# A change to a kernel

A Trainium2 kernel in raw Bass. Each change is traced through the code before it is run; then its result is given, and at the end why.

## The inputs

From the reference program:

~~~python
kernel_name = 'mk_seq_preln_d1_jaxref_r8_f59ed2'
_drawn_inputs = setup_inputs
def setup_inputs(seed: int=0):
    np.random.seed(seed)
    _w = jnp.asarray
    def _L0_attn_setup():
        import jax, jax.numpy as jnp
        import numpy as np
        NUM_HEADS = 16
        def _stablemax3_s(x):
            pos = 1.0 + x * (1.0 + 0.5 * x * (1.0 + x / 3.0))
            neg = 1.0 / (1.0 - x * (1.0 - 0.5 * x * (1.0 - x / 3.0)))
            return jnp.where(x >= 0, pos, neg)
        def stablemax3(logits, axis=-1):
            logits = logits - jnp.max(logits, axis=axis, keepdims=True)
            s = _stablemax3_s(logits)
            return s / jnp.sum(s, axis=axis, keepdims=True)
        key = jax.random.key(seed)
        k1, k2, k3 = jax.random.split(key, 3)
        B, S, D = (2, 256, 128)
        x = jax.random.normal(k1, (B, S, D), dtype=jnp.float32)
        w_qkv = jax.random.normal(k2, (3 * D, D), dtype=jnp.float32) * 0.02
        w_out = jax.random.normal(k3, (D, D), dtype=jnp.float32) * 0.02
        b_out = jnp.zeros((D,), dtype=jnp.float32)
        return {'x': x, 'w_qkv': w_qkv, 'w_out': w_out, 'b_out': b_out}
    _L0_attn_in = _L0_attn_setup()
    def _L0_ffn_setup():
        import jax, jax.numpy as jnp
        import numpy as np
        B, S, D, F, E, K = (4, 256, 128, 512, 4, 2)
        key = jax.random.key(seed)
        k = jax.random.split(key, 6)
        x = jax.random.normal(k[0], (B, S, D), jnp.float32)
        router_w = jax.random.normal(k[1], (D, E), jnp.float32) * D ** (-0.5)
        router_b = jnp.zeros((E,), jnp.float32)
        w1 = jax.random.normal(k[2], (E, D, F), jnp.float32) * 0.02
        w3 = jax.random.normal(k[3], (E, D, F), jnp.float32) * 0.02
        w2 = jax.random.normal(k[4], (E, F, D), jnp.float32) * 0.02
        return {'x': x, 'router_w': router_w, 'router_b': router_b, 'w1': w1, 'w3': w3, 'w2': w2}
    _L0_ffn_in = _L0_ffn_setup()
    _d = {'L0_attn_x': _L0_attn_in['x'], 'L0_attn_w_qkv': _L0_attn_in['w_qkv'], 'L0_attn_w_out': _L0_attn_in['w_out'], 'L0_attn_b_out': _L0_attn_in['b_out'], 'L0_ffn_router_w': _L0_ffn_in['router_w'], 'L0_ffn_router_b': _L0_ffn_in['router_b'], 'L0_ffn_w1': _L0_ffn_in['w1'], 'L0_ffn_w3': _L0_ffn_in['w3'], 'L0_ffn_w2': _L0_ffn_in['w2']}
    _x0 = _d['L0_attn_x']
    _d['L0_attn_x'] = jax.random.normal(jax.random.fold_in(jax.random.key(seed), 1), (32, 256, 128), dtype=_x0.dtype)
    del _x0
    return _d
def setup_inputs(seed=0):
    import zlib
    import numpy as np
    out = dict(_drawn_inputs(seed))
    spreads = {'L0_attn_b_out': (0.0, 0.1), 'L0_ffn_router_b': (0.0, 0.8)}
    factors = {'L0_attn_w_qkv': 8.0,
     'L0_attn_w_out': 8.0,
     'L0_ffn_router_w': 8.0,
     'L0_ffn_w1': 6.373,
     'L0_ffn_w3': 6.343,
     'L0_ffn_w2': 6.352}
    for name, (base, spread) in spreads.items():
        noise = np.random.default_rng([zlib.crc32(name.encode()), seed]).standard_normal(out[name].shape)
        drawn = base * np.exp(spread * noise) if base else spread * noise
        out[name] = jnp.asarray(drawn.astype(out[name].dtype))
    for name, factor in factors.items():
        out[name] = (out[name] * factor).astype(out[name].dtype)
    return out
~~~

## The kernel

This version passes the check below. Parts that the changes do not touch are left out, as marked.

~~~python
import concourse.bass as bass
from concourse import mybir
from contextlib import ExitStack
def attention_then_experts_kernel(nc: bass.Bass, x: bass.AP, w_qkv: bass.AP, w_out: bass.AP, b_out: bass.AP,
                                  router_w: bass.AP, router_b: bass.AP, w1: bass.AP, w3: bass.AP, w2: bass.AP,
                                  out: bass.AP):
    F32 = mybir.dt.float32
    F32R = mybir.dt.float32r
    ALU = mybir.AluOpType
    ACT = mybir.ActivationFunctionType
    AX = mybir.AxisListType
    B, S, D = x.shape
    E, _, F = w1.shape
    H = 16
# ... lines 15 to 17 left out
    C = S // 128
    G = H // 4
    FB = F // 128
    NB = E * FB
    U = G * C
    TILE = 32
    TERMS = 4
    HALF = 32
    MROW = 2 * HALF
    ROWS = MROW + 2
    GP = H // 2
# ... lines 29 to 34 left out
    with ctx:
        def sb(name, shape, dt=F32):
            return ctx.enter_context(nc.sbuf_tensor(name, shape, dt))
        def sem(name):
            return ctx.enter_context(nc.semaphore(name))
        ident = sb("ident", [128, 128])
# ... lines 41 to 49 left out
        earlier = sb("earlier", [128, E, E])
# ... lines 51 to 56 left out
        qk = sb("qk", [128, 2 * S])
        qk_split = sb("qk_split", [128, 2, 2, S], F32R)
        q_tile = sb("q_tile", [128, G, S], F32R)
        k_tile = sb("k_tile", [128, G, S], F32R)
        k_stack = [sb(f"k_stack{i}", [128, GP, S], F32R) for i in range(2)]
        q_pad = [sb(f"q_pad{i}", [128, GP, 2, S], F32R) for i in range(2)]
        v_pad = [sb(f"v_pad{i}", [128, C, H, 48]) for i in range(2)]
        mx = sb("mx", [128, H, C])
        m_split = sb("m_split", [64, 128], F32R)
# ... lines 66 to 77 left out
        mean_var = sb("mean_var", [128, 2 * C, 2])
        eps_all = sb("eps_all", [128, 2 * C])
# ... lines 80 to 83 left out
        ln_var = sb("ln_var", [128, 2 * C])
        rstd0 = sb("rstd0", [128, 2 * C])
# ... lines 86 to 105 left out
        sc = ctx.enter_context(nc.psum_tensor("sc", [128, 2, 4 * S], F32))
        banks = ctx.enter_context(nc.psum_tensor("banks", [128, 3, 2 * S], F32))
        up_b, up_a = banks[:, 0, :], banks[:, 1, :]
        pv = banks[:, 2, :].rearrange("p (a t) -> p a t", a=2)
        spare = banks[:, 1:3, :].rearrange("p a t -> p (a t)")
        router_out = up_b[:, C * D:C * D + C * E].rearrange("p (c e) -> p c e", c=C)
        misc = ctx.enter_context(nc.psum_tensor("misc", [128, 512], F32))
        late_sets = ((up_a, up_b), (sc[:, 0, 0:2 * S], sc[:, 0, 2 * S:4 * S]), (sc[:, 1, 0:2 * S], sc[:, 1, 2 * S:4 * S]))
        late_router = banks[:, 2, C * D:C * D + C * E].rearrange("p (c e) -> p c e", c=C)
        b_bank = [banks[:, 2, :] if u in (3, 5, 7) else up_b for u in range(UP)]
        score_buf = [(sc[:, 0, :], sc[:, 1, :], spare)[u % 3] for u in range(U)]
        def qk_out_of(m):
# ... lines 118 to 125 stand in the diff
        ld_w1 = sem("ld_w1")
        ld_w3 = sem("ld_w3")
        ld_experts = sem("ld_experts")
# ... lines 129 to 131 left out
        blank = [sem(f"blank{i}") for i in range(2)]
# ... lines 133 to 139 left out
        agg_ok = sem("agg_ok")
        var_ok = sem("var_ok")
        lnv_ok = sem("lnv_ok")
        rstd0_ok = sem("rstd0_ok")
        newton_step = sem("newton_step")
        rstd_ok = sem("rstd_ok")
        xn_ok = sem("xn_ok")
        xn2_ok = sem("xn2_ok")
        xnT_full = sem("xnT_full")
# ... lines 149 to 152 left out
        qk_full = sem("qk_full")
        qk_out = sem("qk_out")
        qk_hi_ok = sem("qk_hi_ok")
        qk_ok = sem("qk_ok")
        v_full = sem("v_full")
        v_ok = sem("v_ok")
        qk_stored = sem("qk_stored")
        stacked = [sem(f"stacked{i}") for i in range(2)]
# ... lines 161 to 166 stand in the diff
        first_tiled = [sem(f"first_tiled{i}") for i in range(2)]
        m_stacked = [sem(f"m_stacked{i}") for i in range(2)]
        w_full = sem("w_full")
# ... lines 170 to 206 left out
        STORED = 16 * 3
        TILED = 16 * 2
        FIRST_TILED = 16 * 2 * TERMS
        STACKED = 16 * 3
# ... lines 211 to 214 left out
        def has(i, off):
            return not isinstance(i, int) or 0 <= no(i, off) < B
        def after(eng, s, count):
            if not isinstance(count, int) or count > 0:
                eng.wait_ge(s, count)
# ... lines 220 to 244 left out
        def blank_stacks(eng, par):
            if par == 0:
                eng.wait_ge(xn_ok, 1)
            eng.memset(k_stack[par][:].bitcast(F32), 1.0).then_inc(blank[par], 1)
            eng.memset(q_pad[par][:].bitcast(F32), 0.0).then_inc(blank[par], 1)
        def tile_group(tile, r, g):
            return tile[r::TERMS, g, :].bitcast(F32)
        def group_part(part, g):
            return qk_split[TILE * g:TILE * (g + 1), part % 2, part // 2, :].bitcast(F32)
        def store_queries(eng):
            for k in range(2):
                eng.dma_start(scratch[0][:, 2 * k:2 * k + 2, :],
                              qk_split[:, 0, k, :].unsqueeze(1).to_broadcast([128, 2, S]).bitcast(F32)).then_inc(qk_stored, 16)
        def store_keys(eng):
            both = qk_split[:, 1, :, :].rearrange("p a t -> p (a t)")
            eng.dma_start(scratch[1].rearrange("e (u a) t -> e u (a t)", u=2),
                          both.unsqueeze(1).to_broadcast([128, 2, 2 * S]).bitcast(F32)).then_inc(qk_stored, 16)
        def tile_part(of):
            return scratch[of].rearrange("(g e) r t -> (e r) g t", g=G)
# ... lines 264 to 267 left out
        def load_stack(eng, par):
            eng.dma_start(k_stack[par][0:MROW, :, :].bitcast(F32), stack_part()).then_inc(stacked[par], 16)
        def load_pad(eng, par):
            for j in range(2):
                eng.dma_start(q_pad[par][HALF * j:HALF * (j + 1), :, j, :].bitcast(F32),
                              pad_part(j)).then_inc(stacked[par], 16)
        block = ctx.enter_context(nc.Block())
        @block.sync
        def _(sp):
# ... lines 277 to 293 left out
            def first_half(i, off):
# ... lines 295 to 304 left out
                if has(i, off + 1):
# ... lines 306 to 308 left out
                    if isinstance(i, int) and n == 0:
                        sp.wait_ge(first_tiled[1], TILED)
                    store_keys(sp)
                    if isinstance(i, int) and n == -1:
                        for r, part in enumerate((1, 3, 1, 3)):
                            sp.dma_start(tile_group(k_tile, r, 0), group_part(part, 0)).then_inc(first_tiled[0], 16)
# ... lines 315 to 321 left out
                if has(i, off + 1):
                    sp.wait_ge(qk_stored, stored_qk)
                    after(sp, s_full, scored)
                    if isinstance(i, int) and n == -1:
                        sp.dma_start(k_tile[:, 1:G, :].bitcast(F32), tile_part(1)[:, 1:G, :]).then_inc(first_tiled[1], 16)
                    else:
                        sp.dma_start(k_tile[:].bitcast(F32), tile_part(1)).then_inc(tiled, 16)
                        sp.dma_start(q_tile[:].bitcast(F32), tile_part(0)).then_inc(tiled, 16)
                    after(sp, w_full, w_used)
                    if isinstance(i, int) and 0 <= n + 1 < 2:
                        sp.wait_ge(blank[par], 2)
                    if not (isinstance(i, int) and n == -1):
                        load_stack(sp, par)
                    load_pad(sp, par)
                if isinstance(i, int) and n == 1:
                    sp.dma_start(w2_sb[:], w2.rearrange("e (c p) d -> p (e c) d", p=128)).then_inc(ld_experts, 16)
# ... lines 338 to 343 stand in the diff
                added, out_at = value(n - 1), address((n - 2) * S * D)
                gates_at, gates_read = value(GATE * n), value(16 * (n - 1))
                xn_used, x_from = value(n + 3), address((n + 3) * S * D)
                if has(i, off + 3):
                    sp.wait_ge(xn_ok, xn_used)
# ... lines 349 to 357 stand in the diff
                    sp.dma_start(batch_at(out, out_at), y_acc[par][:]).then_inc(stored[par], 16)
                if has(i, off - 1) and not (isinstance(i, int) and n == B - 1):
                    par = (off - 1) % 2
# ... lines 361 to 372 left out
        def _(pool):
            nc.gpsimd.memset(ident[:], 0.0).then_inc(consts_ok, 1)
# ... lines 375 to 391 left out
            def low_weights(k, lo, hi):
                pool.wait_ge(w_hi_ok, k + 1)
                nc.gpsimd.tensor_tensor(lo[:].rearrange("p e f -> p (e f)"),
                                        hid[:, NB // 2 * k:NB // 2 * (k + 1), :].rearrange("p n t -> p (n t)"),
                                        hi[:].rearrange("p e f -> p (e f)").bitcast(F32),
                                        ALU.subtract).then_inc(split_ok, 1)
            def first_half(i, off):
                if has(i, off + 1) and not (isinstance(i, int) and no(i, off) == -1):
                    m = no(i, off) + 1
                    pool.wait_ge(qk_out, m)
                    after(pool, qk_stored, STORED * m)
                    if isinstance(i, int) and m == 1:
                        pool.wait_ge(first_tiled[0], FIRST_TILED)
                    whole = qk[:].rearrange("p (s t) -> p s t", s=2)
                    nc.gpsimd.tensor_tensor(qk_split[:, :, 0, :], whole, zero[:].unsqueeze(2).to_broadcast([128, 2, S]),
                                            ALU.add).then_inc(qk_hi_ok, 1)
                    pool.wait_ge(qk_hi_ok, m + 1)
                    nc.gpsimd.tensor_tensor(qk_split[:, :, 1, :], whole, qk_split[:, :, 0, :].bitcast(F32),
                                            ALU.subtract).then_inc(qk_ok, 1)
                if isinstance(i, int) and no(i, off) == 0:
                    low_weights(0, w1_lo, w1_hi)
                if isinstance(i, int) and no(i, off) == 1:
                    low_weights(1, w3_lo, w3_hi)
                    pool.wait_ge(proj_ok, 4)
                    nc.gpsimd.tensor_tensor(proj_hi[:].rearrange("p s d -> p (s d)"),
                                            proj_T[:, 0:2, :].rearrange("p s d -> p (s d)"),
                                            zero[:].to_broadcast([128, 2 * D]), ALU.add).then_inc(proj_split_ok, 1)
                    pool.wait_ge(proj_split_ok, 1)
                    nc.gpsimd.tensor_tensor(proj_lo[:].rearrange("p s d -> p (s d)"),
                                            proj_T[:, 0:2, :].rearrange("p s d -> p (s d)"),
                                            proj_hi[:].rearrange("p s d -> p (s d)").bitcast(F32),
                                            ALU.subtract).then_inc(proj_split_ok, 1)
# ... lines 424 to 428 left out
            def second_half(i, off):
                lo, hi = (0 if has(i, off - 1) else C), (2 * C if has(i, off + 2) else C)
                if lo < hi:
# ... lines 432 to 436 left out
                    pool.wait_ge(agg_ok, k + 1)
                    nc.gpsimd.tensor_tensor(var_eps[:, s], mean_var[:, s, 1], eps_all[:, s], ALU.add).then_inc(var_ok, 1)
# ... lines 439 to 441 left out
                    pool.wait_ge(rstd0_ok, k + 1)
                    nc.gpsimd.tensor_tensor(newton[:, s], rstd0[:, s], rstd0[:, s], ALU.mult).then_inc(newton_step, 1)
# ... lines 444 to 453 left out
                    nc.gpsimd.tensor_tensor(rstd[:, s], rstd0[:, s], newton[:, s], ALU.mult).then_inc(rstd_ok, 1)
# ... lines 455 to 466 left out
                if has(i, off - 1):
# ... lines 468 to 470 left out
                    nc.gpsimd.tensor_tensor(xn2_hi[:], xn2_T[:], zero[:].to_broadcast([128, S]),
                                            ALU.add).then_inc(xn2_hi_ok, 1)
                    pool.wait_ge(xn2_hi_ok, m + 1)
                    nc.gpsimd.tensor_tensor(xn2_lo[:], xn2_T[:], xn2_hi[:].bitcast(F32),
                                            ALU.subtract).then_inc(xn2_lo_ok, 1)
                    if settled(no(i, off)) and has(i, off + 2):
# ... lines 477 to 479 left out
                        nc.gpsimd.tensor_tensor(xn_split[:, 0, :], xn_T[:], zero[:].to_broadcast([128, S]),
                                                ALU.add).then_inc(xn_hi_ok, 1)
                        pool.wait_ge(xn_hi_ok, n - 1)
                        nc.gpsimd.tensor_tensor(xn_split[:, 1, :], xn_T[:], xn_split[:, 0, :].bitcast(F32),
                                                ALU.subtract).then_inc(xn_lo_ok, 1)
# ... lines 485 to 488 left out
                    nc.gpsimd.tensor_tensor(above[:].rearrange("p c i j -> p (c i j)"),
                                            above[:].rearrange("p c i j -> p (c i j)"),
                                            equal[:].rearrange("p c i j -> p (c i j)"),
                                            ALU.add).then_inc(rank_step, 1)
                    j, step = E // 2, 2
                    while j:
                        pool.wait_ge(rank_step, RANK * m + step)
                        dst = above[:, :, :, 0:j] if j > 1 else rank[:].unsqueeze(3)
                        nc.gpsimd.tensor_tensor(dst, above[:, :, :, 0:j], above[:, :, :, j:2 * j],
                                                ALU.add).then_inc(rank_step, 1)
# ... lines 499 to 501 left out
                if has(i, off):
# ... lines 503 to 505 left out
                    nc.gpsimd.tensor_tensor(x_resb[:], x_res[:], b_out_all[:].unsqueeze(1).to_broadcast([128, C, D]),
                                            ALU.add).then_inc(xres_ok, 1)
            def drain():
                m, k, s = B - 1, B + 2, slice(0, C)
                pool.wait_ge(agg_ok, k + 1)
                nc.gpsimd.tensor_tensor(var_eps[:, s], mean_var[:, s, 1], eps_all[:, s], ALU.add).then_inc(var_ok, 1)
                pool.wait_ge(var_ok, k + 1)
                nc.gpsimd.tensor_tensor(half_var[:, s], var_eps[:, s], minus_half[:, s], ALU.mult).then_inc(newton_step, 1)
                pool.wait_ge(rstd0_ok, k + 1)
                nc.gpsimd.tensor_tensor(newton[:, s], rstd0[:, s], rstd0[:, s], ALU.mult).then_inc(newton_step, 1)
# ... lines 516 to 518 left out
                nc.gpsimd.tensor_tensor(newton[:, s], newton[:, s], three_halves[:, s], ALU.add).then_inc(newton_step, 1)
                pool.wait_ge(newton_step, 4 * k + 4)
                nc.gpsimd.tensor_tensor(rstd[:, s], rstd0[:, s], newton[:, s], ALU.mult).then_inc(rstd_ok, 1)
# ... lines 522 to 526 left out
                nc.gpsimd.tensor_tensor(above[:].rearrange("p c i j -> p (c i j)"),
                                        above[:].rearrange("p c i j -> p (c i j)"),
                                        equal[:].rearrange("p c i j -> p (c i j)"), ALU.add).then_inc(rank_step, 1)
                j, step = E // 2, 2
                while j:
                    pool.wait_ge(rank_step, RANK * m + step)
                    dst = above[:, :, :, 0:j] if j > 1 else rank[:].unsqueeze(3)
                    nc.gpsimd.tensor_tensor(dst, above[:, :, :, 0:j], above[:, :, :, j:2 * j],
                                            ALU.add).then_inc(rank_step, 1)
                    j, step = j // 2, step + 1
            over_batches(pool, first_half, second_half)
# ... lines 538 to 543 stand in the diff
                    act.preload_act_table_set("silu_and_others")
                def square(u):
                    if not has(i, off):
                        return
                    k = U * n + u
# ... lines 549 to 552 left out
                def silu(u):
                    if not has(i, off - 2):
                        return
                    k = UP * (n - 2) + u
# ... lines 557 to 572 stand in the diff
                        act.wait_ge(consts_v, 3 + 2 * par)
                    act.wait_ge(v_full, m + 1)
# ... lines 575 to 580 stand in the diff
                    nc.scalar.copy(o_T[:], pv).then_inc(o_ok, 1)
                def attention_T_copied():
                    m = n - 1
                    act.wait_ge(attnT_full, m + 1)
                    after(act, res_full, m)
                    nc.scalar.copy(attn_T[:], misc[:, 0:S]).then_inc(attnT_ok, 1)
# ... lines 587 to 589 left out
                if settled(n):
                    if has(i, off + 1):
                        values_copied()
                    silu(1)
                    values_T_copied()
                    square(2)
                    silu(2)
                    square(3)
                    silu(3)
                    square(4)
                    silu(4)
                    square(5)
                    silu(5)
                    square(6)
                    attention_T_copied()
                    silu(6)
                    square(7)
                    silu(7)
                    return
                if early:
# ... lines 610 to 616 stand in the diff
                silu(1)
                if not early:
                    square(2)
                silu(2)
                if not early:
                    square(3)
                silu(3)
                if not early:
                    square(4)
                silu(4)
# ... lines 627 to 631 left out
                silu(5)
# ... lines 633 to 637 left out
            def second_half(i, off):
# ... lines 639 to 641 left out
                def high_weights(k, hi):
                    nc.scalar.copy(hi[:].rearrange("p e f -> p (e f)"),
                                   hid[:, NB // 2 * k:NB // 2 * (k + 1), :].rearrange("p n t -> p (n t)")
                                   ).then_inc(w_hi_ok, 1)
                def log_of(g):
                    act.wait_ge(poly_ok, U * n + C * (g + 1))
                    nc.scalar.activation(poly[:, C * g:C * (g + 1), :], poly[:, C * g:C * (g + 1), :], ACT.Ln,
                                         bias=2.0).then_inc(ln_ok, 1)
                def weights_of(g):
                    act.wait_ge(ln_ok, G * n + g + 1)
                    nc.scalar.activation(poly[:, C * g:C * (g + 1), :], poly[:, C * g:C * (g + 1), :], ACT.Exp,
                                         scale=-1.0).then_inc(p_ok, 1)
                if has(i, off):
                    log_of(0)
# ... lines 656 to 669 stand in the diff
                    nc.scalar.dma_start(hid[:, NB // 2:NB, :].rearrange("p (e k) t -> p e (k t)", e=E),
                                        w3.rearrange("e d f -> d e f")).then_inc(ld_w3, 16)
                if isinstance(i, int) and n == -1:
                    act.wait_ge(ld_w1, 16)
# ... lines 674 to 679 stand in the diff
                    log_of(2)
                    weights_of(0)
                    weights_of(1)
# ... lines 683 to 685 left out
                for g in range(G):
                    if settled(n):
                        break
                    if has(i, off) and g < G - 1:
# ... lines 690 to 692 left out
                if has(i, off - 1):
# ... lines 694 to 696 left out
                    nc.scalar.activation(exp_l[:], shifted[:], ACT.Exp).then_inc(exp_ok, 1)
            def drain():
                def silu(m, u):
                    k = UP * m + u
                    act.wait_ge(a_full, k + 1)
                    after(act, hid_ok, k - 1 if u > 1 else k - u)
                    nc.scalar.activation(silu_a[:, u % 2, :], late_set(m, u)[0], ACT.Silu).then_inc(silu_ok, 1)
                m, k, s = B - 1, B + 2, slice(0, C)
                act.preload_act_table_set("silu_and_others")
                act.wait_ge(pv_full, G * B)
                act.wait_ge(oq_full, B - 1)
                nc.scalar.copy(o_T[:], pv).then_inc(o_ok, 1)
# ... lines 709 to 712 left out
                nc.scalar.copy(attn_T[:], misc[:, 0:S]).then_inc(attnT_ok, 1)
# ... lines 714 to 717 left out
                nc.scalar.activation(ln_var[:, s], var_eps[:, s], ACT.Ln).then_inc(lnv_ok, 1)
                act.wait_ge(lnv_ok, k + 1)
                act.wait_ge(rstd_ok, k)
                nc.scalar.activation(rstd0[:, s], ln_var[:, s], ACT.Exp, scale=-0.5).then_inc(rstd0_ok, 1)
# ... lines 722 to 729 left out
                nc.scalar.activation(exp_l[:], shifted[:], ACT.Exp).then_inc(exp_ok, 1)
# ... lines 731 to 735 left out
        def _(dve):
# ... lines 737 to 751 left out
            def attention_added(i, off):
# ... lines 753 to 757 left out
                nc.vector.tensor_tensor(y_acc[par][:].rearrange("p c d -> p (c d)"), misc[:, 0:C * D],
                                        x_resb[:].rearrange("p c d -> p (c d)"), ALU.add).then_inc(y_ok, C)
# ... lines 760 to 825 left out
            def second_half(i, off):
                n = no(i, off)
                def router_T():
# ... lines 829 to 832 left out
                    nc.vector.tensor_copy(xn2_T[:], misc[:, 0:S]).then_inc(xn2_out, 1)
                lo, hi = (0 if has(i, off - 1) else C), (2 * C if has(i, off + 2) else C)
# ... lines 835 to 841 left out
                def means():
# ... lines 843 to 845 left out
                    last.then_inc(agg_ok, 1)
# ... lines 847 to 850 left out
                def scores_max(u):
                    dve.wait_ge(s_full, U * (n + 1) + u + 1)
                    by_row = mx[:].rearrange("p (g j) c -> p j c g", j=2)
                    nc.vector.tensor_reduce(by_row[:, :, :, u], score_buf[u].rearrange("p (j c t) -> p j c t", j=2, c=C),
                                            AX.X, ALU.min, negate=True).then_inc(s_used, 1)
                def queries_and_keys_copied():
                    m = n + 2
                    dve.wait_ge(qk_full, m + 1)
                    if isinstance(i, int) and m == 0:
# ... lines 860 to 862 left out
                        nc.vector.tensor_tensor(qk_split[:, :, 1, :], whole, qk_split[:, :, 0, :].bitcast(F32),
                                                ALU.subtract).then_inc(qk_ok, 1)
                        return
                    after(dve, qk_ok, m)
                    nc.vector.tensor_copy(qk[:], qk_out_of(m)).then_inc(qk_out, 1)
                def queries_T():
# ... lines 869 to 871 left out
                    nc.vector.tensor_copy(xn_T[:], misc[:, S:2 * S]).then_inc(xnT_ok, 1)
                def experts_added():
                    m, par = n - 2, off % 2
                    dve.wait_ge(down_full, m + 1)
                    nc.vector.tensor_tensor(y_acc[par][:], up_b[:, 0:C * D].rearrange("p (c d) -> p c d", c=C), y_acc[par][:], ALU.add).then_inc(acc_ok, 1)
                def biased_logits():
# ... lines 878 to 880 left out
                    nc.vector.tensor_tensor(logits[:], router_out, router_b_all[:].unsqueeze(1).to_broadcast([128, C, E]),
                                            ALU.add).then_inc(lg_ok, 1)
                def shifted_logits():
# ... lines 884 to 888 left out
                    nc.vector.tensor_tensor(shifted[:], logits[:], top_l[:].unsqueeze(2).to_broadcast([128, C, E]),
                                            ALU.subtract).then_inc(shift_ok, 1)
                def maxima_out():
# ... lines 892 to 901 stand in the diff
                    nc.vector.tensor_tensor(above[:], l_j, l_i, ALU.is_gt)
                    nc.vector.tensor_tensor(equal[:], l_j, l_i, ALU.is_equal).then_inc(compared, 1)
                def gate_step(k):
# ... lines 905 to 909 left out
                    if k == 1:
                        dve.wait_ge(gates_ok, GATE * m + 1)
                        op = nc.vector.tensor_reduce(chosen_sum[:], chosen[:], AX.X, ALU.add)
# ... lines 913 to 951 left out
                if isinstance(i, int) and n == -2:
                    projections()
                    dve.wait_ge(rstd_ok, 1)
                    for c in range(C):
                        last = nc.vector.tensor_scalar(xn[:, c, :], x_in[:, c, :], mean_var[:, C + c, 0:1],
                                                       rstd[:, C + c:C + c + 1], ALU.subtract, ALU.mult)
# ... lines 958 to 964 left out
                for u in range(U):
                    if u == 6 and has(i, off - 1):
# ... lines 967 to 972 stand in the diff
                    maxima_out()
                if has(i, off - 1):
                    biased_logits()
                    shifted_logits()
                if has(i, off + 2) and not (isinstance(i, int) and n == -1):
# ... lines 978 to 984 stand in the diff
                        gate_step(k)
                if has(i, off + 3):
                    input_statistics(n + 3)
            def drain():
# ... lines 989 to 998 left out
                def normalized():
                    by_head = misc[:].rearrange("p (a j b e) -> p a j b e", a=C * G // 2, j=4, e=16)
                    dve.wait_ge(oq_full, B)
                    nc.vector.reciprocal(den_r[:], misc[:].rearrange("p (h e) -> p h e", e=16)[:, :, HD]).then_inc(den_ok, 1)
# ... lines 1003 to 1011 left out
                def attention_added():
# ... lines 1013 to 1015 left out
                    for c in range(C):
                        nc.vector.tensor_tensor(y_acc[par][:, c, :], misc[:, c * D:(c + 1) * D],
                                                x_resb[:, c, :], ALU.add).then_inc(y_ok, 1)
                def statistics():
# ... lines 1020 to 1026 left out
                    last.then_inc(agg_ok, 1)
                def normalized_sum():
                    dve.wait_ge(rstd_ok, k + 1)
                    dve.wait_ge(agg_ok, k + 1)
# ... lines 1031 to 1035 left out
                def up_operand():
                    dve.wait_ge(xn2T_full, B)
                    nc.vector.tensor_copy(q_tile[:, 0, :], misc[:, 0:S]).then_inc(xn2_hi_ok, 1)
                    dve.wait_ge(xn2_hi_ok, B)
                    nc.vector.tensor_tensor(q_tile[:, 1, :], misc[:, 0:S], q_tile[:, 0, :].bitcast(F32),
                                            ALU.subtract).then_inc(xn2_lo_ok, 1)
                    dve.wait_ge(xn2_lo_ok, m)
                    dve.wait_ge(lg_full, m)
                    nc.vector.tensor_copy(xn2_T[:], misc[:, 0:S]).then_inc(xn2_out, 1)
                def router():
# ... lines 1046 to 1054 left out
                    nc.vector.tensor_tensor(shifted[:], logits[:], top_l[:].unsqueeze(2).to_broadcast([128, C, E]),
                                            ALU.subtract).then_inc(shift_ok, 1)
# ... lines 1057 to 1062 left out
                def chosen_gates():
# ... lines 1064 to 1067 left out
                    nc.vector.tensor_reduce(chosen_sum[:], chosen[:], AX.X, ALU.add).then_inc(gates_ok, 1)
# ... lines 1069 to 1115 left out
        def _(pe):
# ... lines 1117 to 1122 left out
            def spare_products(dst, count):
                for _ in range(count):
                    nc.tensor.matmul(dst[:, 0:128], ident[:], ident[:], start=True, stop=True)
# ... lines 1126 to 1130 left out
            def weighted_values(i, off, g):
                n, par = no(i, off), off % 2
                pe.wait_ge(p_ok, G * n + g + 1)
                if g == 0:
                    pe.wait_ge(v_ok, n + 1)
# ... lines 1136 to 1138 left out
                    if has(i, off + 1):
                        pe.wait_ge(s_used, U * (n + 1) + 6)
# ... lines 1141 to 1173 left out
            def late_operand(m):
                return (xn2_hi[:], xn2_lo[:]) if m == LATE else (q_tile[:, 0, :], q_tile[:, 1, :])
            def late_up_a(m, u):
                if m == LATE and u < 3:
                    pe.wait_ge(poly_ok, U * B)
# ... lines 1179 to 1183 left out
            def late_up_b(m, u):
                if m > LATE or u > 2:
                    pe.wait_ge(hid_ok, late_used(m, u))
# ... lines 1187 to 1197 stand in the diff
                    pe.wait_ge(poly_ok, U * m + u - 1)
                dst = distance_buf(m, u)
                for c in range(C):
                    last = nc.tensor.matmul(dst[:, 2 * c * S:2 * (c + 1) * S], k_stack[par][0:ROWS, u, c * 128:(c + 1) * 128],
                                            q_pad[par][0:ROWS, u, :, :].rearrange("p j t -> p (j t)"), start=True, stop=True)
                last.then_inc(w_full, 1)
            def output_projection(i, off):
# ... lines 1205 to 1207 left out
                for c in range(C):
                    last = nc.tensor.matmul(misc[:, c * D:(c + 1) * D], attn_T[:, c * 128:(c + 1) * 128],
                                            proj_T[:, 3, :], start=True, stop=True)
                last.then_inc(res_full, 1)
            def first_half(i, off):
# ... lines 1213 to 1217 left out
                def distance(u):
                    if has(i, off):
                        distances(i, off, u)
                def values():
                    if not has(i, off + 1):
                        return
                    m = n + 1
                    if isinstance(i, int) and m == 0:
# ... lines 1226 to 1231 stand in the diff
                    last.then_inc(v_full, 1)
                def spares(count):
                    if isinstance(i, int) and 0 <= n <= 1:
                        spare_products(up_b if n == 0 else banks[:, 2, :], count)
                def values_T():
# ... lines 1237 to 1240 left out
                    if has(i, off + 1):
                        pe.wait_ge(v_ok, n + 2)
                    else:
                        pe.wait_ge(xn2_out, m)
                        if has(i, off):
                            pe.wait_ge(m_ok, n + 1)
# ... lines 1247 to 1259 left out
                if settled(n):
# ... lines 1261 to 1267 left out
                    distance(3)
# ... lines 1269 to 1272 left out
                    distance(4)
                    up_a_unit(i, off - 2, 4)
                    distance(5)
                    up_b_unit(i, off - 2, 4)
                    up_a_unit(i, off - 2, 5)
                    distance(6)
                    attention_T()
                    up_a_unit(i, off - 2, 6)
                    distance(7)
                    up_b_unit(i, off - 2, 5)
# ... lines 1283 to 1288 stand in the diff
                values()
                if isinstance(i, int) and n == 1:
                    distance(2)
                    weighted_values(i, off - 1, 1)
                    distance(3)
                    weighted_values(i, off - 1, 2)
                    distance(4)
                    weighted_values(i, off - 1, 3)
                    distance(5)
                    values_T()
                    distance(6)
                    spares(2)
                    distance(7)
                    attention_T()
                    spares(2)
# ... lines 1304 to 1334 left out
            def second_half(i, off):
# ... lines 1336 to 1339 left out
                def scores(g):
                    m, par = n + 1, (off + 1) % 2
                    if isinstance(i, int) and m == 0:
                        pe.wait_ge(first_tiled[min(g, 1)], (FIRST_TILED, TILED)[min(g, 1)])
# ... lines 1344 to 1346 left out
                    else:
# ... lines 1348 to 1351 left out
                        pe.wait_ge(s_used, U * m + 2 * g - 1)
# ... lines 1353 to 1386 left out
                def queries_operand():
                    m = n + 2
                    pe.wait_ge(xn_ok, m + 1)
                    after(pe, v_ok, m)
                    if has(i, off - 1):
                        pe.wait_ge(xn2_out, n)
                    for c in range(C):
                        last = nc.tensor.transpose(misc[:, S + c * 128:S + (c + 1) * 128], xn[:, c, :], ident[:])
                    last.then_inc(xnT_full, 1)
                def router_logits():
                    m = n - 1
                    pe.wait_ge(xn2_out, m + 1)
                    after(pe, acc_ok, m)
                    for c in range(C):
# ... lines 1401 to 1406 stand in the diff
                        pe.wait_ge(xn2_out, n)
                    if settled(n) and has(i, off + 2) or isinstance(i, int) and n == -1:
                        pe.wait_ge(xnT_ok, n + 3)
                    for part in range(2):
                        last = nc.tensor.matmul(misc[32 * part:32 * (part + 1), 0:128],
                                                   mx[:].rearrange("p h c -> p (h c)"), ident[:], start=True, stop=True)
                    last.then_inc(mT_full, 1)
                def queries_and_keys():
                    m = n + 2
                    pe.wait_ge(xnT_ok, m + 1)
                    if has(i, off + 1) and not (isinstance(i, int) and m == 1):
                        pe.wait_ge(m_ok, n + 2)
                    dst = qk_out_of(m)
                    if settled(n):
                        if isinstance(i, int) and n == 2:
                            pe.wait_ge(proj_split_ok, 2)
                        pe.wait_ge(xn_lo_ok, n - 1)
                        for s in range(2):
                            last = exact(dst[:, s * S:(s + 1) * S], (proj_hi[:, s, :], proj_lo[:, s, :]),
                                         (xn_split[:, 0, :], xn_split[:, 1, :]))
                        last.then_inc(qk_full, 1)
                        return
                    nc.tensor.matmul(dst[:, 0:S], proj_T[:, 0, :], xn_T[:], start=True, stop=True)
                    nc.tensor.matmul(dst[:, S:2 * S], proj_T[:, 1, :], xn_T[:], start=True,
                                     stop=True).then_inc(qk_full, 1)
# ... lines 1432 to 1468 left out
                if filling:
                    spare_products(up_b, 4)
# ... lines 1471 to 1474 left out
                if filling:
                    spare_products(up_b, 4)
# ... lines 1477 to 1479 left out
                if filling:
                    spare_products(up_b, 4)
                down(1, 1)
# ... lines 1483 to 1496 stand in the diff
                    spare_products(up_b, 3)
                    queries_and_keys()
# ... lines 1499 to 1502 left out
                if has(i, off + 2) and not (isinstance(i, int) and n <= 0):
                    queries_operand()
                if has(i, off + 1) and not (isinstance(i, int) and -1 <= n <= 0):
# ... lines 1506 to 1513 stand in the diff
                    up_b_unit(i, off - 1, 0)
                if has(i, off + 2) and not (isinstance(i, int) and -1 <= n <= 0):
                    queries_and_keys()
# ... lines 1517 to 1608 left out
~~~

## The check

Each version is built for the chip and then run in the instruction-level simulator with its race detector on. The run must end, and the outputs must be finite and agree with the reference within bounds. A version can fail by a data race, a semaphore race, a deadlock, NaN or inf, wrong values, a read of memory that it has not written, or a refusal by the build. The simulator fills memory that was never written with NaN and refuses most reads of bytes that still belong to an earlier tile. The race detector takes semaphore waits and drains, with what follows from them, as order. Queue order serves between TensorE's matmuls and transposes, except in the row-tile case below; on another engine it does not order a compute instruction's write after an earlier compute instruction's read, whatever the distance. It also counts as data races, when nothing orders them, two engines on one PSUM bank and 32-partition quadrant, reads included; two matmuls from different row tiles of one tiling mode into one bank and quadrant; and two Pool instructions in which different Q7 cores both read or both write the same 16 partitions, the cores being counted from each operand's start partition. A wait on an engine's compute instruction covers its earlier compute instructions. Most reads of SBUF or PSUM bytes last written under another tensor's name are refused, padding included.

## Change 1, to the kernel above

~~~diff
--- before.py
+++ after.py
@@ -118,8 +118,10 @@
             return up_b if isinstance(m, int) and m == 1 else misc[:]
         low = banks[:, 0:2, :].rearrange("p a t -> p (a t)")
         def distance_buf(m, u):
-            if isinstance(m, int) and 0 <= m < 2:
-                return (sc[:, 0, :], sc[:, 1, :], (spare, low)[m])[u % 3]
+            if isinstance(m, int) and m == 0:
+                return (spare, sc[:, 0, :], sc[:, 1, :])[u % 3]
+            if isinstance(m, int) and m == 1:
+                return (sc[:, 0, :], sc[:, 1, :], low)[u % 3]
             return sc[:, u % 2, :]
         ld_proj = sem("ld_proj")
         ld_bias = sem("ld_bias")
@@ -161,6 +163,11 @@
         s_full = sem("s_full")
         s_used = sem("s_used")
         mT_full = sem("mT_full")
+        mT_early = sem("mT_early")
+        mx_early_hi = sem("mx_early_hi")
+        m_early_ok = sem("m_early_ok")
+        m_early = sem("m_early")
+        m_late = sem("m_late")
         mx_hi_ok = sem("mx_hi_ok")
         m_ok = sem("m_ok")
         tiled = sem("tiled")
@@ -338,6 +345,9 @@
                 if has(i, off):
                     after(sp, xres_ok, res_used)
                     sp.dma_start(x_res[:], batch_at(x, y_from)).then_inc(xr_loaded, 16)
+            def maxima_rows(part, half):
+                return sp.dma_start(q_pad[0][MROW + part:MROW + part + 1, half * GP // 2:(half + 1) * GP // 2, :, :].bitcast(F32),
+                                    m_split[32 * part + H * half:32 * part + H * (half + 1), :].bitcast(F32))
             def second_half(i, off):
                 n = no(i, off)
                 m_split_at = value(n + 2)
@@ -349,9 +359,17 @@
                     sp.dma_start(x_in[:], batch_at(x, x_from)).then_inc(x_loaded, 16)
                 if has(i, off + 1):
                     par = (off + 1) % 2
+                    if isinstance(i, int) and n == -1:
+                        sp.wait_ge(m_early_ok, 1)
+                        maxima_rows(0, 0).then_inc(m_early, 16)
+                        maxima_rows(1, 0).then_inc(m_early, 16)
                     sp.wait_ge(m_ok, m_split_at)
-                    sp.dma_start(q_pad[par][MROW:ROWS, :, :, :].bitcast(F32),
-                                 m_split[:].bitcast(F32)).then_inc(m_stacked[par], 16)
+                    if isinstance(i, int) and n == -1:
+                        maxima_rows(0, 1).then_inc(m_late, 16)
+                        maxima_rows(1, 1).then_inc(m_stacked[0], 16)
+                    else:
+                        sp.dma_start(q_pad[par][MROW:ROWS, :, :, :].bitcast(F32),
+                                     m_split[:].bitcast(F32)).then_inc(m_stacked[par], 16)
                 if has(i, off - 2):
                     par = off % 2
                     sp.wait_ge(acc_ok, added)
@@ -538,6 +556,12 @@
             drain()
         @block.scalar
         def _(act):
+            def input_variance(k, s):
+                act.wait_ge(agg_ok, k + 1)
+                nc.scalar.activation(ln_var[:, s], mean_var[:, s, 1], ACT.Ln, bias=eps_all[:, 0:1]).then_inc(lnv_ok, 1)
+                act.wait_ge(lnv_ok, k + 1)
+                after(act, rstd_ok, k)
+                nc.scalar.activation(rstd0[:, s], ln_var[:, s], ACT.Exp, scale=-0.5).then_inc(rstd0_ok, 1)
             def first_half(i, off):
                 n = no(i, off)
                 if has(i, off - 2):
@@ -557,16 +581,6 @@
                     act.wait_ge(a_full, k + 1)
                     after(act, hid_ok, k - 1 if u > 1 else k - u)
                     nc.scalar.activation(silu_a[:, u % 2, :], up_a[:], ACT.Silu).then_inc(silu_ok, 1)
-                silu(0)
-                if isinstance(i, int) and n == -1:
-                    act.wait_ge(qk_ok, 1)
-                    store_queries(nc.scalar)
-                    for r, part in enumerate((0, 0, 2, 2)):
-                        nc.scalar.dma_start(tile_group(q_tile, r, 0), group_part(part, 0)).then_inc(first_tiled[0], 16)
-                    act.wait_ge(qk_stored, STORED)
-                    nc.scalar.dma_start(q_tile[:, 1:G, :].bitcast(F32), tile_part(0)[:, 1:G, :]).then_inc(first_tiled[1], 16)
-                    act.wait_ge(blank[0], 1)
-                    load_stack(nc.scalar, 0)
                 def values_copied():
                     m, par = n + 1, (off + 1) % 2
                     if isinstance(i, int) and m < 2:
@@ -575,6 +589,18 @@
                     after(act, pv_full, G * (m - 1))
                     nc.scalar.copy(v_pad[par][:, :, :, 16:16 + HD],
                                    misc[:, 0:C * D].rearrange("p (c h d) -> p c h d", c=C, d=HD)).then_inc(v_ok, 1)
+                silu(0)
+                if isinstance(i, int) and n == -1:
+                    act.wait_ge(qk_ok, 1)
+                    store_queries(nc.scalar)
+                    for r, part in enumerate((0, 0, 2, 2)):
+                        nc.scalar.dma_start(tile_group(q_tile, r, 0), group_part(part, 0)).then_inc(first_tiled[0], 16)
+                    input_variance(1, slice(C, 2 * C))
+                    values_copied()
+                    act.wait_ge(qk_stored, STORED)
+                    nc.scalar.dma_start(q_tile[:, 1:G, :].bitcast(F32), tile_part(0)[:, 1:G, :]).then_inc(first_tiled[1], 16)
+                    act.wait_ge(blank[0], 1)
+                    load_stack(nc.scalar, 0)
                 def values_T_copied():
                     act.wait_ge(pv_full, G * n)
                     after(act, oq_full, n - 1)
@@ -610,7 +636,7 @@
                     square(2)
                     square(3)
                     square(4)
-                if has(i, off + 1):
+                if has(i, off + 1) and not (isinstance(i, int) and n == -1):
                     values_copied()
                 if has(i, off - 1):
                     values_T_copied()
@@ -656,14 +682,8 @@
                 if settled(n):
                     log_of(1)
                 lo, hi = (0 if has(i, off - 1) else C), (2 * C if has(i, off + 2) else C)
-                if lo < hi:
-                    k = n + 2
-                    s = slice(lo, hi)
-                    act.wait_ge(agg_ok, k + 1)
-                    nc.scalar.activation(ln_var[:, s], mean_var[:, s, 1], ACT.Ln, bias=eps_all[:, 0:1]).then_inc(lnv_ok, 1)
-                    act.wait_ge(lnv_ok, k + 1)
-                    after(act, rstd_ok, k)
-                    nc.scalar.activation(rstd0[:, s], ln_var[:, s], ACT.Exp, scale=-0.5).then_inc(rstd0_ok, 1)
+                if lo < hi and not (isinstance(i, int) and n == -1):
+                    input_variance(n + 2, slice(lo, hi))
                 if isinstance(i, int) and n == -2:
                     nc.scalar.dma_start(hid[:, 0:NB // 2, :].rearrange("p (e k) t -> p e (k t)", e=E),
                                         w1.rearrange("e d f -> d e f")).then_inc(ld_w1, 16)
@@ -674,6 +694,8 @@
                     high_weights(0, w1_hi)
                     act.wait_ge(xnT_full, 2)
                     nc.scalar.copy(xn_T[:], misc[:, S:2 * S]).then_inc(xnT_ok, 1)
+                    act.wait_ge(qk_full, 2)
+                    nc.scalar.copy(qk[:], qk_out_of(1)).then_inc(qk_out, 1)
                     act.wait_ge(ld_w3, 16)
                     high_weights(1, w3_hi)
                 if settled(n):
@@ -892,10 +914,22 @@
                     m = n + 1
                     dve.wait_ge(mT_full, m + 1)
                     after(dve, m_stacked[off % 2], pair_count(i, off, 16))
+                    if isinstance(i, int) and m == 0:
+                        dve.wait_ge(m_early, 32)
                     nc.vector.tensor_scalar(m_split[:], misc[0:64, 0:128], 1.0, None, ALU.add).then_inc(mx_hi_ok, 1)
                     dve.wait_ge(mx_hi_ok, m + 1)
                     nc.vector.scalar_tensor_tensor(m_split[32:64, :], misc[32:64, 0:128], 1.0,
                                                    m_split[32:64, :].bitcast(F32), ALU.add, ALU.subtract).then_inc(m_ok, 1)
+                def early_maxima_out():
+                    dve.wait_ge(mT_early, 1)
+                    for part in range(2):
+                        last = nc.vector.tensor_scalar(m_split[32 * part:32 * part + H, :], up_b[32 * part:32 * part + H, 0:128],
+                                                       1.0, None, ALU.add)
+                    last.then_inc(mx_early_hi, 1)
+                    dve.wait_ge(mx_early_hi, 1)
+                    nc.vector.scalar_tensor_tensor(m_split[32:32 + H, :], up_b[32:32 + H, 0:128], 1.0,
+                                                   m_split[32:32 + H, :].bitcast(F32),
+                                                   ALU.add, ALU.subtract).then_inc(m_early_ok, 1)
                 def compare():
                     l_j = logits[:].unsqueeze(2).to_broadcast([128, C, E, E])
                     l_i = logits[:].unsqueeze(3).to_broadcast([128, C, E, E])
@@ -967,6 +1001,8 @@
                         router_T()
                     if has(i, off + 1):
                         scores_max(u)
+                    if u == 4 and isinstance(i, int) and n == -1:
+                        early_maxima_out()
                 if has(i, off - 2):
                     experts_added()
                 if has(i, off + 1):
@@ -978,7 +1014,7 @@
                     queries_T()
                 if has(i, off - 1):
                     compare()
-                if has(i, off + 2):
+                if has(i, off + 2) and not (isinstance(i, int) and n == -1):
                     queries_and_keys_copied()
                 if has(i, off - 1):
                     for k in range(GATE):
@@ -1187,11 +1223,20 @@
                 up(u, late_set(m, u)[1], w3_hi, w3_lo, b_full, late_operand(m))
             def distances(i, off, u):
                 m, par = no(i, off), off % 2
-                if u == 0:
+                if isinstance(i, int) and m == 0:
+                    if u == 0:
+                        pe.wait_ge(stacked[0], STACKED)
+                        pe.wait_ge(m_early, 32)
+                    if u < 3:
+                        pe.wait_ge(s_used, U - 2 + u)
+                    if u == 4:
+                        pe.wait_ge(m_late, 16)
+                        pe.wait_ge(m_stacked[0], 16)
+                elif u == 0:
                     pe.wait_ge(s_used, U * (m + 1))
                     pe.wait_ge(stacked[par], pair_count(i, off, STACKED))
                     pe.wait_ge(m_stacked[par], pair_count(i, off, 16))
-                elif isinstance(i, int) and m < 2:
+                if isinstance(i, int) and m < 2:
                     if u > 2:
                         pe.wait_ge(poly_ok, U * m + u - 2)
                 elif u > 1:
@@ -1226,6 +1271,8 @@
                         pe.wait_ge(qk_ok, 1)
                     else:
                         pe.wait_ge(qk_out, m)
+                    if isinstance(i, int) and m == 1:
+                        pe.wait_ge(m_ok, 1)
                     for c in range(C):
                         last = nc.tensor.matmul(misc[:, c * D:(c + 1) * D], xn_T[:, c * 128:(c + 1) * 128],
                                                 proj_T[:, 2, :], start=True, stop=True)
@@ -1283,6 +1330,15 @@
                     up_a_unit(i, off - 2, 7)
                     up_b_unit(i, off - 2, 6)
                     up_b_unit(i, off - 2, 7)
+                    return
+                if isinstance(i, int) and n == 0:
+                    distance(1)
+                    distance(2)
+                    values()
+                    for u in range(3, U):
+                        distance(u)
+                        spares(2)
+                    spares(8)
                     return
                 distance(0)
                 distance(1)
@@ -1401,6 +1457,13 @@
                         cs = slice(c * 128, (c + 1) * 128)
                         last = nc.tensor.matmul(router_out[:, c, :], xn2_T[:, cs], rw[:], start=True, stop=True)
                     last.then_inc(lg_full, 1)
+                def early_maxima_T():
+                    pe.wait_ge(s_used, U // 2)
+                    for part in range(2):
+                        last = nc.tensor.matmul(up_b[32 * part:32 * part + H, 0:128],
+                                                mx[:, 0:H // 2, :].rearrange("p h c -> p (h c)"), ident[:],
+                                                start=True, stop=True)
+                    last.then_inc(mT_early, 1)
                 def maxima_T():
                     pe.wait_ge(s_used, U * (n + 2))
                     if has(i, off - 1):
@@ -1483,14 +1546,19 @@
                 if has(i, off - 1):
                     router_operand()
                 down(1, 2)
+                if isinstance(i, int) and n == -1:
+                    early_maxima_T()
+                    queries_operand()
                 score(3)
-                if isinstance(i, int) and n <= 0:
+                if isinstance(i, int) and n in (-2, 0):
                     queries_operand()
                 down(1, 3)
                 if isinstance(i, int) and n == -1:
-                    spare_products(up_b, 3)
+                    pe.wait_ge(m_early_ok, 1)
+                    queries_and_keys()
+                    spare_products(misc[:, S:2 * S], 8)
+                    distances(0, 0, 0)
                     maxima_T()
-                    queries_and_keys()
                 if isinstance(i, int) and n == 0:
                     spare_products(up_b, 12)
                     maxima_T()
@@ -1506,8 +1574,6 @@
                     maxima_T()
                 if has(i, off - 1):
                     router_logits()
-                if isinstance(i, int) and n == -1:
-                    spare_products(up_a, 14)
                 if has(i, off - 1):
                     up_a_unit(i, off - 1, 0)
                 if has(i, off - 1):
~~~

### Trace

1. Hunks in order.
- `distance_buf(0,u)` becomes `(spare, sc0, sc1)[u%3]`; m=1 is unchanged.
- Five semaphores are added: `mT_early`, `mx_early_hi`, `m_early_ok`, `m_early`, `m_late`.
- SP: `maxima_rows` splits the row DMA into `q_pad[0]` into four for n=-1.
- ACT: `input_variance` becomes a helper. For n=-1 it and `values_copied` now stand in the first half between the q_tile DMAs. ACT also takes the `qk` copy of batch 1 from DVE.
- DVE: `early_maxima_out` comes after u==4, `maxima_out` waits `m_early`, and the qk copy is skipped at n=-1.
- PE: new waits in `distances` and `values`, a new n==0 branch, `early_maxima_T` into `up_b`, `queries_operand` before `score(3)`, spares into `misc[:, S:2S]`, `distances(0,0,0)` at n=-1, and the `up_a` spares removed.

2. Shapes of the row DMAs. H=16, GP=8, C=2. `maxima_rows(part, half)` writes row 64+part, u from 4·half to 4·half+3, which is 4·2·256=2048 elements. It reads 16 rows of 128, also 2048. `m_split` row h·2+c holds head h, chunk c, and head h is u=h//2, j=h%2, so the flat order agrees. The old DMA also paired [2,8,2,256] with [64,128].

3. Early transpose. `scores_max(u)` writes heads 2u and 2u+1, so u=0..3 give heads 0..7. `pe.wait_ge(s_used, U // 2)` is 4 and covers exactly those. `mx[:, 0:8, :]` gives 16 contiguous columns. The outputs start at partitions 0 and 32, two column tiles with all 128 rows, the form `maxima_T` already uses. Meanwhile DVE writes heads 8 and up, which are other bytes.

4. Does DVE or PE wait in a circle at n=-1? DVE runs maxima 0..4, then `dve.wait_ge(mT_early, 1)`. PE has issued `scores(2)` (u 4,5) before `early_maxima_T`, so maxima 4 can finish. PE then does `queries_operand`, which waits `xn_ok` 2 and `v_ok` 1, before `score(3)`. If DVE normalised batch 1 after its score loop, this would lock. The statements after the loop are visible and contain no normalisation at n=-1, and the u==6 block needs `has(i, off - 1)`, so it sits elsewhere, in left-out lines. It needs `rstd`, hence `rstd0` from ACT.

5. ACT chain. `input_variance(1, slice(C,2C))` uses the same k=n+2=1 and slice as before (lo=C, hi=2C). It waits `agg_ok` 2, produced by DVE before the score loop by the same reasoning. Even the first score group needs only `first_tiled[0]`=128, and ACT's four DMAs for it precede this wait. `rstd_ok` 1 belongs to batch 0. The Ln overwrite of `ln_var` follows `agg_ok` 2, which DVE gives after its n=-2 `rstd_ok` 1 wait, so the earlier Exp read is ordered. `values_copied` waits `v_full` 1; PE's `values()` for m=0 needs only `qk_ok` 1. No cycle appears.

6. `up_b` at n=-1. Early maxima are written, DVE reads them with three operations, and the last raises `m_early_ok`. PE waits for it before `queries_and_keys` writes `up_b`. Could the n=0 spares overwrite `up_b` while ACT reads it for `qk`? The first `spares` follows `values()`, which has `pe.wait_ge(qk_out, m)` with m=1, raised by ACT's copy. That closes the suspicion. DVE's later `qk_out` increment needs `qk_full` 3, issued by PE after that wait, so the two incrementers are ordered.

7. `misc` at n=-1. Transposes go to columns 256..511 after `v_ok` 1. ACT's `xn_T` copy precedes `xnT_ok` 2, which `queries_and_keys` awaits; only then come the spares into `misc[:, S:2S]`. `maxima_T` writes rows 0..63, and DVE reads them. `values` m=1 formerly got this order through DVE's qk copy; now `pe.wait_ge(m_ok, 1)` supplies it.

8. Is `m_split` rewritten while DMAs read it? At m=0, `dve.wait_ge(m_early, 32)` covers both early DMAs. At m=1 DVE waits `m_stacked`. It also waits `mT_full` 2, issued by PE after distance(4), where PE waited `m_late` 16 and `m_stacked[0]` 16. The order follows transitively.

9. `q_pad[0]` and `k_stack[0]`. SP waited `blank[par]` 2 before the pad loads, hence before the row DMAs. `stacked[0]` is one ACT stack load plus two pad loads, 48=STACKED. Distance 0 reads u=0 of rows 0..65, with `m_early` 32 covering its rows; the late DMAs write u 4..7. Distances 1..3 use the early rows too, and u=4 waits for the late ones.

10. Distance buffers. Score units take sc0,sc1,spare,sc0,sc1,spare,sc0,sc1. Distance 0 on `spare` follows unit 5: `s_used` 6 = U-2+0. Distance 1 on sc0 follows unit 6 (7), distance 2 on sc1 follows unit 7 (8). From u=3, `poly_ok` u-2 covers the reader three units earlier. The `up_a` spares, which would have hit `spare`, are gone.

11. Next users: batch 1's scores. The last distances now lie in sc1 (u=5), spare (u=6), sc0 (u=7), formerly spare, sc0, sc1. Score 0 on sc0 now needs `poly_ok` 8, not 7. Its wait is in left-out lines; scores are issued in pairs, and score 1 on sc1 already required 8, as the visible `s_used` wait `U * m + 2 * g - 1` serves a pair. If `poly_ok` is awaited per pair too, this holds; a per-unit wait would be a race, but nothing printed shows one.

12. Remaining liveness. PE waits `m_early` 32 before `maxima_T`; SP issues those DMAs after `m_early_ok`, and DVE needs `maxima_T` only after its loop. SP's late DMAs need `m_ok`, and PE needs them only at n=0, u=4. ACT reaches the xn_T and qk copies after `ld_w1` alone. The n==0 branch issues distances 1..7 and `values` once each.

13. Operands. `early_maxima_out` reads one PSUM tensor and one SBUF tensor at partition 32, with a wait on `mx_early_hi` between hi and lo. ACT's copy goes from PSUM to SBUF fp32. All are legal.

14. Forecast: a pass. The riskiest access is the early write and reuse of `up_b`, closed by `pe.wait_ge(m_early_ok, 1)` and `values`' wait on `qk_out`. The residual doubt is the left-out wait of batch 1's first scores, which would show as a data race.

Verdict before the run: it passes the check (chance of passing: 80 in 100).

### Result

The version passed the check. It also gave the right result on a Trainium2 chip.

## Why change 1 passed

A near version failed with a data race:

~~~text
PsumBankConflict: PSUM bank conflict (core 0): DVE READ(misc) and the earlier PE WRITE(misc) both use PSUM bank 7, partitions 0-31, and nothing orders them: the earlier instruction is PE instruction #61 and engine DVE is only synchronized with PE instructions through #59.
Prior Instruction I-3625 :  PE Matmult out=[dt.float32@misc_set+384:[[512, 128], [1, 128]]] in=[dt.float32@ident_set:[[128, 128], [1, 128]], dt.float32@xn_set+128:[[256, 128], [1, 128]]] start_tensor_calc=True stop_tensor_calc=True is_transpose=True tile_size=(128, 128) tile_position=(0, 0)  update:S[xnT_full]++1
[cut]
~~~

From that version to this one:

~~~diff
--- before.py
+++ after.py
@@ -924,9 +924,9 @@
                     dve.wait_ge(mT_early, 1)
                     for part in range(2):
-                        last = nc.vector.tensor_scalar(m_split[32 * part:32 * part + H, :], misc[32 * part:32 * part + H, 0:128],
+                        last = nc.vector.tensor_scalar(m_split[32 * part:32 * part + H, :], up_b[32 * part:32 * part + H, 0:128],
                                                        1.0, None, ALU.add)
                     last.then_inc(mx_early_hi, 1)
                     dve.wait_ge(mx_early_hi, 1)
-                    nc.vector.scalar_tensor_tensor(m_split[32:32 + H, :], misc[32:32 + H, 0:128], 1.0,
+                    nc.vector.scalar_tensor_tensor(m_split[32:32 + H, :], up_b[32:32 + H, 0:128], 1.0,
                                                    m_split[32:32 + H, :].bitcast(F32),
                                                    ALU.add, ALU.subtract).then_inc(m_early_ok, 1)
@@ -1460,7 +1460,6 @@
                 def early_maxima_T():
                     pe.wait_ge(s_used, U // 2)
-                    pe.wait_ge(v_ok, 1)
                     for part in range(2):
-                        last = nc.tensor.matmul(misc[32 * part:32 * part + H, 0:128],
+                        last = nc.tensor.matmul(up_b[32 * part:32 * part + H, 0:128],
                                                 mx[:, 0:H // 2, :].rearrange("p h c -> p (h c)"), ident[:],
                                                 start=True, stop=True)
@@ -1468,6 +1467,4 @@
                 def maxima_T():
                     pe.wait_ge(s_used, U * (n + 2))
-                    if isinstance(i, int) and n == -1:
-                        pe.wait_ge(m_early_ok, 1)
                     if has(i, off - 1):
                         pe.wait_ge(xn2_out, n)
@@ -1553,5 +1550,4 @@
                     early_maxima_T()
                     queries_operand()
-                    spare_products(up_b, 3)
                 score(3)
                 if isinstance(i, int) and n in (-2, 0):
@@ -1559,4 +1555,5 @@
                 down(1, 3)
                 if isinstance(i, int) and n == -1:
+                    pe.wait_ge(m_early_ok, 1)
                     queries_and_keys()
                     spare_products(misc[:, S:2 * S], 8)
~~~

The place most likely to break is PE running on while DVE takes the early maxima out of PSUM. PE writes them to `up_b[32 * part:32 * part + H, 0:128]` and goes straight into `queries_operand()`, whose transposes fill `misc[:, S + c * 128:...]`, another bank. DVE's three reads end in `m_early_ok`. The next printed PE write to `up_b` is `queries_and_keys()` (`qk_out_of(1)` is `up_b`), and `pe.wait_ge(m_early_ok, 1)` stands before it.

The near version kept the early maxima in `misc`. Its message names the PE transpose into `misc_set+384` from `xn_set+128`, the c=1 transpose of `queries_operand()`, against a DVE read of `misc` in bank 7, partitions 0-31. DVE was synchronized only through PE #59, likely the second early matmul; the read is likely `early_maxima_out`'s. Disjoint columns do not help. The three `spare_products(up_b, 3)` matmuls there would have hit the new bank under the same reads, so they go too.

The deciding rule is that two engines on one PSUM bank and 32-partition quadrant need an order, reads included. The message applies it; the Trainium skill (PSUM — Partial Sum Buffer) states that the hardware raises an error for it. The chip run gave the right result; no chip run of the near version is given.

The trace in hindsight. Step 6 decided it, with step 7 for `misc`: it names the three DVE reads of `up_b`, `m_early_ok` before `queries_and_keys`, and `qk_out` before the n=0 spares. Step 12 is false: "ACT reaches the xn_T and qk copies after `ld_w1` alone"; the qk copy is reached only past `act.wait_ge(xnT_full, 2)`, and waits `qk_full` 2 besides. Nothing turned on it. Step 4 on where batch 1 is normalised, and step 11 on batch 1's first score waits, rested on left-out lines. The pass shows no deadlock and no reported race there. The recounted numbers hold: 2048 elements per row DMA, `STACKED` 48, `FIRST_TILED` 128, `s_used` 6, 7 and 8 for distances 0, 1 and 2.

To carry over. When a change adds a small early PSUM result that another engine reads, list every PE write issued between its producing matmul and the reader's semaphore, and check each by bank and 32-partition quadrant, not by columns.
